# A change to a kernel

A Trainium2 kernel in raw Bass. Each change is traced through the code before it is run; then its result is given, and at the end why.

## The inputs

From the reference program:

~~~python
kernel_name = 'mk_gnn_preln_d2_gnn_r8_5f0a21'
~~~

The reference program's inputs, by name, type and shape:

~~~text
x: float32 [1250, 512]
src: int32 [20000]
dst: int32 [20000]
edge_type_2: int32 [20000]
node_vec1: float32 [1250, 1]
L0_gnn_f_w1: float32 [64, 16]
L0_gnn_f_b1: float32 [16]
L0_gnn_f_w2: float32 [16, 16]
L0_gnn_f_b2: float32 [16]
L0_gnn_s1_w: float32 [4, 16, 512]
L0_gnn_s1_b: float32 [4, 512]
L0_gnn_b1_w: float32 [4, 16, 512]
L0_gnn_b1_b: float32 [4, 512]
L0_gnn_wq: float32 [4, 512, 512]
L0_gnn_bq: float32 [4, 512]
L0_gnn_wk: float32 [4, 512, 512]
L0_gnn_bk: float32 [4, 512]
L0_gnn_wv: float32 [4, 512, 512]
L0_gnn_bv: float32 [4, 512]
L0_gnn_wo: float32 [4, 512, 512]
L0_gnn_bo: float32 [4, 512]
L0_gnn_s2_w: float32 [4, 16, 512]
L0_gnn_s2_b: float32 [4, 512]
L0_gnn_b2_w: float32 [4, 16, 512]
L0_gnn_b2_b: float32 [4, 512]
L0_gnn_m_w1: float32 [4, 512, 512]
L0_gnn_m_b1: float32 [4, 512]
L0_gnn_m_w2: float32 [4, 512, 512]
L0_gnn_m_b2: float32 [4, 512]
L1_gnn_basis1: float32 [30, 512, 512]
L1_gnn_att1: float32 [2, 30]
L1_gnn_gate_w1: float32 [2, 512, 1]
L1_gnn_root1: float32 [512, 512]
L1_gnn_bias1: float32 [512]
L1_gnn_basis2: float32 [30, 512, 512]
L1_gnn_att2: float32 [2, 30]
L1_gnn_gate_w2: float32 [2, 512, 1]
L1_gnn_root2: float32 [512, 512]
L1_gnn_bias2: float32 [512]
~~~

## The kernel

This version passes the check below. Parts that the changes do not touch are left out, as marked.

~~~python
import math
import concourse.bass as bass
from concourse import mybir
from contextlib import ExitStack
def gnn_kernel(nc, x_in, src, dst, edge_type, noise,
               f_w1, f_b1, f_w2, f_b2, s1_w, s1_b, b1_w, b1_b, wq, bq, wk, bk, wv, bv, wo, bo,
               s2_w, s2_b, b2_w, b2_b, m_w1, m_b1, m_w2, m_b2,
               basis1, att1, gate_w1, root1, bias1, basis2, att2, gate_w2, root2, bias2, out,
               edge_table, x_lat, score_bias, adj, rel_w, h_rgcn):
    fp32, f32r, bf16, f16 = mybir.dt.float32, mybir.dt.float32r, mybir.dt.bfloat16, mybir.dt.float16
    i32, i16 = mybir.dt.int32, mybir.dt.int16
    ALU, ACT, AX = mybir.AluOpType, mybir.ActivationFunctionType, mybir.AxisListType
    N, D = x_in.shape
    E = src.shape[0]
    T = 125
    NT = N // T
    W = 2 * T
    NP = N // W
    LAYERS = wq.shape[0]
    C = f_w2.shape[0]
    F2 = f_w1.shape[0]
    H = D // 128
# ... lines 23 to 29 left out
    EC = -(-E // 128)
    EF = E // 128
    assert EC == EF + 1
    NB = 2 * NT
    GE = 256
    NG = (EC * 128 + NB * (GE - 1)) // GE
    TC = NG * GE // 128
    R, B = att1.shape
    QL = 8
    SORT_BATCH = 8
    Q = D // 4
    ctx = ExitStack()
    with ctx:
# ... lines 43 to 81 left out
        v_hi = m("v_hi", [T, NT, D], f32r)
        v_lo = m("v_lo", [T, NT, D], f32r)
# ... lines 84 to 95 left out
        mod3 = [[m(f"{n}_mod{h}", [96, D], f32r) for n in ("scale", "bias")] for h in range(2)]
        x_first = m("x_first", [T, 2, D])
        m = Map(SCRATCH)
        wk_hi = m("wk_hi", [128, 4, D], f32r)
        wk_lo, wk_raw = with_raw(m, "wk_lo", [128, 4, D])
        wq_hi = m("wq_hi", [128, 4, D], f32r)
        wq_lo, wq_raw = with_raw(m, "wq_lo", [128, 4, D])
        wv_hi = m("wv_hi", [128, 4, D], f32r)
        wv_lo, wv_raw = with_raw(m, "wv_lo", [128, 4, D])
        x_second = m("x_second", [T, 2, D])
        yt = [m(f"yt{i}", [T, 2, D]) for i in range(2)]
        yT_hi, yT_lo = [], []
# ... lines 108 to 110 left out
        bv3 = m("bv3", [128, D], f32r)
# ... lines 112 to 159 left out
        wr_hi, wr_lo, wr_raw = (wk_hi, wv_hi, wq_hi), (wk_lo, wv_lo, wq_lo), (wk_raw, wv_raw, wq_raw)
# ... lines 161 to 216 left out
        group_no = m("group_no", [1, NG])
# ... lines 218 to 225 left out
        assert m.at <= W_OUT, (m.at, W_OUT)
        m = Map(PLACE_AT)
        group_ge = m("group_ge", [1, NG, NB])
        m = Map(W_OUT)
        w_out = [m(f"w_out{i}", [128, D]) for i in range(4)]
        m = Map(SCRATCH)
        x0 = [m(f"x0{i}", [T, 2, D]) for i in range(NP)]
        z1 = m("z1", [C, N])
        z2 = m("z2", [C, N])
        assert m.at <= SCRATCH + 4 * 4 * 4 * D
        m = Map(SCRATCH + 4 * 4 * 4 * D)
# ... lines 237 to 243 stand in the diff
        cnt0 = [m(f"cnt0{i}", [T, SW]) for i in range(2)]
        count_t = [m(f"count_t{i}", [T, NB, T], i16) for i in range(2)]
        m.at = max(m.at, SORT_END)
        group_tile = m("group_tile", [1, NG], i32)
        table = m("table", [128, TC, 2])
        assert m.at <= W_OUT
        PS = ctx.enter_context(nc.psum_tensor("PS", [128, 8, 512], fp32))
        class Signal:
            def __init__(self, name, setup=0, layer=0, unit=1):
                self.sem = ctx.enter_context(nc.semaphore(name))
                self.setup, self.layer, self.unit = setup, layer, unit
        def value(s, where, i):
            if isinstance(where, str):
                return ({"setup": 0, "final": s.setup + LAYERS * s.layer}[where] + i + 1) * s.unit
            return where * (s.layer * s.unit) + (s.setup + i + 1) * s.unit
        def wait(eng, s, where, i):
            eng.wait_ge(s.sem, value(s, where, i))
        x_loaded = [Signal(f"x_loaded{p}", 2 if p < NP - 1 else 1, 1 if p < NP - 1 else 2, 32) for p in range(NP)]
        x_stored = [Signal(f"x_stored{p}", 1, 1, 32) for p in range(NP)]
        var_ready = Signal("var_ready")
        rstd_ready = Signal("rstd_ready")
        NORMS = [("setup", 0), ("setup", 1)]
# ... lines 266 to 280 left out
        w_in = [Signal("w_in_k_o", 2, 2, 16), Signal("w_in_1_v", 1, 2, 16), Signal("w_in_2_q", 1, 2, 16)]
# ... lines 282 to 292 left out
        v_ps = Signal("v_ps", 0, 10)
# ... lines 294 to 296 left out
        v_hi_done = Signal("v_hi_done", 0, 10)
        v_lo_done = Signal("v_lo_done", 0, 10)
# ... lines 299 to 333 left out
        basis_in = [plain(f"basis_in{i}") for i in range(3)]
        w_stored = [plain(f"w_stored{i}") for i in range(4)]
# ... lines 336 to 365 left out
        def qkv_bank(s, i):
            return 4 + QKV_GROUPS.index((s, i)) % 4
        def qkv_bank_free(eng, s, i, lay):
            n = QKV_GROUPS.index((s, i))
            if n < 2:
                wait(eng, y_ready, lay, -1)
            elif n < 4:
                wait(eng, yT_lo_done, lay, -1)
            else:
                wait(eng, QKV_GROUPS[n - 4][0], lay, QKV_GROUPS[n - 4][1])
# ... lines 376 to 386 left out
            return 2 * (p - 1) + a
# ... lines 388 to 405 stand in the diff
        def _(sp):
# ... lines 407 to 410 left out
            def load_w(index, w, raw, s):
                sp.dma_start(raw[:], w[index, :, :].rearrange("(c p) d -> p c d", p=128)).then_inc(w_in[s].sem, 16)
# ... lines 413 to 421 stand in the diff
            def load_adj(n):
                for r0, r1 in ROWS:
                    sp.dma_start(adj16[n % 2][r0:r1, :, :], adj[n % NT, r0:r1, :, :]).then_inc(r_adj_in[n % 2], 16)
# ... lines 425 to 438 left out
            for b, a in enumerate((bk, bq, m_b1)):
                sp.dma_start(rows_all[LAYERS * H * b:LAYERS * H * (b + 1), :],
                             a.rearrange("l (c p) -> (l c) p", p=128)).then_inc(fw_in, 16)
            for l, a in enumerate((gate_w1, gate_w2)):
                r0 = 4 * LAYERS * H - 2 * R * 4 + R * 4 * l
                sp.dma_start(rows_all[r0:r0 + R * 4, :],
                             a.rearrange("r (c p) a -> (r c) (p a)", p=128)).then_inc(fw_in, 16)
            sp.wait_ge(att_zeroed, 2)
# ... lines 447 to 475 stand in the diff
                    load_x(1, x_second)
                    load_bv(0)
                for r0, r1 in ROWS:
                    sp.dma_start(adj[t, r0:r1, :, :], count_t[t % 2][r0:r1, :, :]).then_inc(adj_stored[t % 2], 16)
# ... lines 480 to 487 stand in the diff
                sp.wait_ge(sbias_stored[i], 32 * NT // 2)
            for lay in range(LAYERS):
# ... lines 490 to 492 left out
                if lay == 0:
# ... lines 494 to 496 left out
                    load_x(3, x_second)
                for p in range(NP):
                    wait(sp, x_stored[p], lay, -1)
# ... lines 500 to 506 left out
                for p in range(NP):
                    for a in range(2):
                        if p == 0 and a == 0:
                            wait(sp, k_ps, lay, 4 * NP - 1)
                        if p == 1 and a == 0:
                            wait(sp, v_ps, lay, 2 * NP - 1)
# ... lines 513 to 533 left out
                if last:
# ... lines 535 to 541 left out
                    for p in range(NP):
                        sp.wait_ge(r_x1_ready, p + 1)
                        for r0, r1 in ROWS:
                            sp.dma_start(pair_rows(x_lat, p)[r0:r1, :, :], xr[p][r0:r1, :, :]).then_inc(x_stored[p].sem, 16)
# ... lines 546 to 552 left out
                for p in range(NP):
                    wait(sp, x_done, lay, 2 * p + 1)
                    for r0, r1 in ROWS:
                        sp.dma_start(pair_rows(x_lat, p)[r0:r1, :, :], x_res[p][r0:r1, :, :])\
                            .then_inc(x_stored[p].sem, 16)
# ... lines 558 to 563 left out
            for p in range(NP):
                wait(sp, x_stored[p], "final", -1)
            sp.wait_ge(r_h_ready, NP)
            load_adj(1)
            for l in range(2):
# ... lines 569 to 572 left out
                for t in range(NT):
# ... lines 574 to 577 left out
                    if l:
# ... lines 579 to 581 left out
                        sp.dma_start(xres[t % 2][:], x_lat[T * t:T * (t + 1), :]).then_inc(r_xres_in[t % 2], 16)
# ... lines 583 to 588 left out
        def _(pool):
# ... lines 590 to 592 left out
            for l in range(2):
                pool.memset(att_z[l][:], 0.0).then_inc(att_zeroed, 1)
# ... lines 595 to 635 left out
            def cond_low():
                pool.wait_ge(count_zero, 1)
                pool.wait_ge(cond_hi, 1)
                pool.tensor_tensor(cond3[32:32 + C, :], z2[:], cond3[0:C, :].bitcast(fp32), ALU.subtract).then_inc(cond_ready, 1)
# ... lines 640 to 652 left out
            for p in range(2):
                inv_std("setup", p)
# ... lines 655 to 666 left out
        def _(pe):
            def relation_steps(first, count):
                for step in range(first, first + count):
                    n, row = divmod(step, 16)
                    load, q = divmod(step, QL)
                    if row == 0 and n >= 2:
# ... lines 673 to 680 stand in the diff
                for j, (c0, cn) in enumerate(CH):
                    z = pe.matmul(PS[0:C, j, 0:cn], weights[:], inputs[:, c0:c0 + cn], start=True, stop=True)
# ... lines 683 to 687 left out
            pe.wait_ge(att_in, 16 * 2 * R * 4)
            relation_steps(0, STEPS_FIRST)
            step = STEPS_FIRST
            relation_steps(step, STEPS_RANK // 2)
            step += STEPS_RANK // 2
# ... lines 693 to 697 left out
            relation_steps(step, STEPS_RANK // 2)
            step += STEPS_RANK // 2
            for b in range(SORT_BATCHES):
# ... lines 701 to 705 left out
                                  start=(c == 0), stop=(c == EC - 1))
                g.then_inc(sort_used, 1)
# ... lines 708 to 716 stand in the diff
                b = n % 2
                pe.wait_ge(hot_ready, n + 1)
                if n >= 2:
                    pe.wait_ge(group_out, n - 1)
                for h in range(2):
                    for j in range(3):
# ... lines 723 to 730 stand in the diff
                if t >= 2:
                    pe.wait_ge(cnt1_ready, t - 1)
                for k in range(NT):
# ... lines 734 to 742 stand in the diff
                for b in range(2):
# ... lines 744 to 750 left out
            def attention_mods(lay, p, a):
# ... lines 752 to 756 left out
                mods(p, a, mod3[0], 0)
# ... lines 758 to 798 left out
            def rows(bank, a, x_hi, x_lo, w_hi, w_lo, row3, before=None):
                o = PS[0:T, bank, :]
                n = slice(T * a, T * (a + 1))
                for k in range(4):
                    if before:
                        before(k)
                    pe.matmul(o, x_hi[:, k, n], w_hi[:, k, :], start=(k == 0), stop=False)
                    pe.matmul(o, x_hi[:, k, n], w_lo[:, k, :], start=False, stop=False)
                    g = pe.matmul(o, x_lo[:, k, n], w_hi[:, k, :], start=False, stop=(row3 is None and k == 3))
                if row3 is not None:
                    if before:
                        before(4)
                    g = pe.matmul(o, ones_r[:, 0:T], row3[:], start=False, stop=True)
                return g
# ... lines 813 to 825 left out
            pe.wait_ge(basis_out, NW)
            for a in range(2):
                first_mods(0, a)
            for a in range(2):
# ... lines 830 to 835 stand in the diff
                        attention_mods(lay, p + 1, 0)
# ... lines 837 to 841 left out
                    for c in range(4):
                        qkv_bank_free(pe, k_lo_done, 4 * p + c, lay)
                        columns(qkv_bank(k_lo_done, 4 * p + c), c, wk_hi, wk_lo, yT_hi[s], yT_lo[s],
# ... lines 845 to 849 left out
                    for c in range(4):
                        qkv_bank_free(pe, q_done, 4 * p + c, lay)
                        columns(qkv_bank(q_done, 4 * p + c), c, wq_hi, wq_lo, yT_hi[s], yT_lo[s],
                                lo_ready).then_inc(q_ps.sem, 1)
                    if p + 1 < NP:
                        attention_transposed(lay, p + 1, 0)
# ... lines 856 to 866 stand in the diff
                    wait(pe, q_lo_done, lay, i)
# ... lines 868 to 870 left out
                    for x, (q_t, k_t) in enumerate(((q_hi, k_hi), (q_hi, k_lo), (q_lo, k_hi))):
# ... lines 872 to 875 left out
                def turn(i, a):
# ... lines 877 to 881 left out
                    else:
                        wait(pe, v_lo_done, lay, 2 * NP - 1)
# ... lines 884 to 887 left out
                def values(i, half):
# ... lines 889 to 894 left out
                    for k in range(5 * half, 5 * half + 5):
                        for x, (v_t, p_t) in enumerate(((v_hi, pT_hi[s]), (v_hi, pT_lo[s]), (v_lo, pT_hi[s]))):
# ... lines 897 to 899 left out
                        g.then_inc(o_ps.sem, 1)
# ... lines 901 to 906 stand in the diff
                            values(i - 2, a)
                def out_proj(p, a):
# ... lines 909 to 911 left out
                    rows(mlp_bank(x_added, 2 * p + a), a, oT_hi[p % 2], oT_lo[p % 2], wo_hi, wo_lo,
# ... lines 913 to 922 left out
                def second_layer(p):
# ... lines 924 to 926 left out
                    for a in range(2):
                        mlp_bank_free(pe, x_done, 2 * p + a, lay)
                        rows(mlp_bank(x_done, 2 * p + a), a, hT_hi, hT_lo, w2_hi, w2_lo, b23,
# ... lines 930 to 1028 left out
        def _(act):
            def w_high(hi, raw, s, where, i):
                wait(act, w_in[s], where, i)
                act.activation(hi[:], raw[:], ACT.Copy).then_inc(w_hi_done.sem, 1)
            for p in range(NP):
                for r0, r1 in ROWS:
                    act.dma_start(x0[p][r0:r1, :, :], pair_rows(x_in, p)[r0:r1, :, :])\
                        .then_inc(x_loaded[p].sem, 16)
            def node_sums():
                for i in range(NT):
                    p, a = divmod(i, 2)
                    if a == 0:
                        wait(act, x_loaded[p], "setup", 0)
                    if i >= 2:
                        act.wait_ge(x_sums, i - 1)
                    act.activation(sq_junk[a][:], x0[p][:, a, :], ACT.Copy, accum_out=xsum[0:T, i:i + 1]).then_inc(x_sums, 1)
                act.wait_ge(x_sums, NT)
                act.activation(xneg[0:T, :], xsum[0:T, :], ACT.Copy, scale=-1.0 / D).then_inc(x_sums, 1)
                act.wait_ge(x_sums, NT + 1)
                for i in range(NT):
                    if i >= 2:
                        act.wait_ge(x_sums, NT + i)
                    act.activation(sq_junk[i % 2][:], x0[i // 2][:, i % 2, :], ACT.Square, bias=xneg[0:T, i:i + 1],
                                   accum_out=xsq[0:T, i:i + 1]).then_inc(x_sums, 1)
            def node_relu():
                act.wait_ge(x_scaled, 1)
                for p in range(NP):
                    for a in range(2):
                        i = 2 * p + a
# ... lines 1058 to 1078 stand in the diff
            act.activation(ph[:], ph[:], ACT.Sin, scale=2.0 * math.pi).then_inc(sin_done, 1)
            store_weights(1)
            act.wait_ge(bias_cols_ps, 1)
            act.activation(cols_all[:].rearrange("p b c -> p (b c)"), PS[:, 3, 0:4 * LAYERS * H], ACT.Copy).then_inc(cols_out, 1)
            act.wait_ge(z1_ps, 1)
            act.activation(fb[:, 2:3], fb[:, 0:1], ACT.Copy, scale=-1.0).then_inc(z1_exp, 1)
            act.wait_ge(z1_exp, 1)
            for j, (c0, cn) in enumerate(CH):
# ... lines 1087 to 1089 left out
            act.wait_ge(z1_exp, 2)
            act.activation(z2[:], z2[:], ACT.Ln, bias=1.0).then_inc(z1_exp, 1)
# ... lines 1092 to 1105 stand in the diff
                if n >= 2:
# ... lines 1107 to 1131 stand in the diff
                               PS[:, bank + a, 0:4 * T].rearrange("p (c t) -> p c t", c=4), ACT.Copy)\
                    .then_inc(yT_hi_done.sem, 1)
# ... lines 1134 to 1140 stand in the diff
                n = NP * l + p
                act.wait_ge(r_hT_ps, 2 * n + a + 1)
                if p >= 2:
                    act.wait_ge(r_mm_ps, 6 * (n - 1))
                elif l == 0:
                    for q in range(p, p + 2):
                        wait(act, x_stored[q], LAYERS - 1, 0)
                act.activation(rT_hi[p % 2][:, :, T * a:T * (a + 1)],
                               PS[:, TURN_BANK + a, 0:4 * T].rearrange("p (c t) -> p c t", c=4), ACT.Copy)\
# ... lines 1150 to 1157 left out
            for lay in range(LAYERS):
                last = lay + 1 == LAYERS
                def q_high(i):
                    if i >= 4:
                        wait(act, s_ps, lay, 2 * (i - 4) + 1)
# ... lines 1163 to 1168 stand in the diff
                        wait(act, k_ps, lay, 4 * p + c)
                        act.activation(k_hi[:, c, cols], PS[:, qkv_bank(k_lo_done, 4 * p + c), 0:W],
                                       ACT.Identity, bias=cols_all[:, 0, H * lay + c:H * lay + c + 1]).then_inc(k_hi_done.sem, 1)
                    for c in range(4):
                        wait(act, q_ps, lay, 4 * p + c)
                        act.activation(q_raw[:, c, cols], PS[:, qkv_bank(q_done, 4 * p + c), 0:W],
# ... lines 1175 to 1178 left out
                    for a in range(2):
                        if p + 1 < NP and a == 0:
# ... lines 1181 to 1189 stand in the diff
                    u = 2 * i + a
                    wait(act, negmax_ready, lay, u)
                    act.activation(prob[u % 3][:], prob[u % 3][:], ACT.Exp, bias=neg_max[0:T, u % 4:u % 4 + 1],
                                   scale=SCALE, accum_out=den[0:T, u % 4:u % 4 + 1]).then_inc(exp_done.sem, 1)
                def normalise_rest(i, a):
                    u = 2 * i + a
                    wait(act, inv_ready, lay, u)
                    act.activation(prob[u % 3][:, SPLIT:N], prob[u % 3][:, SPLIT:N], ACT.Copy,
                                   scale=inv_den[0:T, u % 4:u % 4 + 1]).then_inc(rest_normed.sem, 1)
                def pT_high(i, a):
# ... lines 1200 to 1204 left out
                    act.activation(pT_hi[i % 2][:, 0:8, n].rearrange("p (b c) t -> p b c t", b=2),
                                   PS[0:T, 3:5, 0:4 * T].rearrange("p b (c t) -> p b c t", c=4), ACT.Copy)
                    act.activation(pT_hi[i % 2][:, 8:10, n],
                                   PS[0:T, 5, 0:2 * T].rearrange("p (c t) -> p c t", c=2), ACT.Copy)\
                        .then_inc(pT_hi_done.sem, 1)
                def head_out(i):
                    p, h = divmod(i, 4)
                    wait(act, o_ps, lay, i)
                    act.activation(q_raw[:, h, W * p:W * (p + 1)], PS[:, 6 + i % 2, 0:W], ACT.Copy)\
                        .then_inc(o_done.sem, 1)
                def o_high(p):
# ... lines 1216 to 1220 left out
                    act.activation(oT_hi[p % 2][:], q_raw[:, :, W * p:W * (p + 1)], ACT.Copy)\
                        .then_inc(oT_hi_done.sem, 1)
                for i in range(4 * NP):
# ... lines 1224 to 1229 stand in the diff
                            q_high(i + 1)
                    if i >= 2:
                        head_out(i - 2)
                    if i >= 4 * NP - 4:
                        k = i - (4 * NP - 4)
                        if k == 0:
                            wait(act, w_in[0], *(("setup", 1) if lay == 0 else (lay - 1, 1)))
                            wait(act, masked, lay, 8 * NP - 9)
                        act.activation(wo_hi[:, k, :], wo_raw[:, k, :], ACT.Copy).then_inc(w_hi_done.sem, 1)
# ... lines 1239 to 1243 left out
                w_high(w1_hi, w1_raw, 1, lay, 0)
                o_high(2)
                head_out(4 * NP - 1)
                w_high(w2_hi, w2_raw, 2, lay, 0)
# ... lines 1248 to 1277 left out
            def adj_high(n):
# ... lines 1279 to 1281 left out
                act.activation(adj_hi[n % 2][:], adj16[n % 2][:], ACT.Copy).then_inc(r_adj_hi, 1)
            for l in range(2):
                for p in range(NP):
                    for a in range(2):
# ... lines 1286 to 1295 left out
                        act.activation(self_term[:, tile, :], PS[0:T, TERM_BANK + 2, :], ACT.Copy).then_inc(r_self_out, 1)
# ... lines 1297 to 1303 left out
                    if p == 3:
                        if l == 0:
                            wait(act, x_stored[3], LAYERS - 1, 0)
# ... lines 1307 to 1317 left out
        def _(v):
# ... lines 1319 to 1323 left out
            def norm_stats(x, *norm):
                n = NORMS.index(norm)
                s = n % 4
                for a in range(2):
                    last = v.bn_stats(bn[0:T, a, :], x[:, a, :])
                link(last)
                v.memset(wait_slot[0:1, 0:1], 0.0)
                for a in range(2):
                    last = v.bn_aggr(mv[0:T, s, 2 * a:2 * a + 2], bn[0:T, a, :])
                link(last)
                v.tensor_scalar(var_eps[0:T, s, :], mv[0:T, s, 1:4:2], EPS, None, ALU.add).then_inc(var_ready.sem, 1)
# ... lines 1335 to 1372 left out
            v.tensor_tensor(own[:], cum[:, :, EC - 1], cum_before[:], ALU.subtract).then_inc(own_ready, 1)
# ... lines 1374 to 1403 left out
            v.wait_ge(sort_used, SORT_BATCHES)
# ... lines 1405 to 1446 left out
            v.wait_ge(count_added, NG)
            def split_mods(where, i, mod):
                wait(v, mod_raw_in, where, i)
                for b in range(2):
                    v.tensor_copy(mod[b][32:32 + C, :], mod_raw[b][0:C, :])
                    last = v.tensor_copy(mod[b][0:C + 1, :], mod_raw[b][0:C + 1, :])
                link(last)
                for b in range(2):
                    last = v.tensor_tensor(mod[b][64:64 + C + 1, :], mod_raw[b][0:C + 1, :],
                                           mod[b][0:C + 1, :].bitcast(fp32), ALU.subtract)
                last.then_inc(mod_ready.sem, 1)
            def w_low(hi, lo, raw, where, i):
                wait(v, w_hi_done, where, i)
                v.tensor_tensor(lo[:], raw[:], hi[:].bitcast(fp32), ALU.subtract).then_inc(w_lo_done.sem, 1)
# ... lines 1461 to 1473 left out
            def yT_low(lay, i, a, hi, lo, bank):
                wait(v, yT_hi_done, lay, i)
                n = slice(T * a, T * (a + 1))
                v.tensor_tensor(lo[:, :, n], PS[:, bank + a, 0:4 * T].rearrange("p (c t) -> p c t", c=4),
                                hi[:, :, n].bitcast(fp32), ALU.subtract).then_inc(yT_lo_done.sem, 1)
# ... lines 1479 to 1494 left out
            for t in range(NT):
# ... lines 1496 to 1506 left out
                    last = v.tensor_scalar(part(cnt1[t % 2]), ps, 1.0, None, ALU.max)
# ... lines 1508 to 1529 stand in the diff
                n = NP * l + p
                v.wait_ge(r_hT_hi, 2 * n + a + 1)
                c = slice(T * a, T * (a + 1))
                v.tensor_tensor(rT_lo[p % 2][:, :, c], PS[:, TURN_BANK + a, 0:4 * T].rearrange("p (c t) -> p c t", c=4),
                                rT_hi[p % 2][:, :, c].bitcast(fp32), ALU.subtract).then_inc(r_hT_lo, 1)
            def node_moments(p):
# ... lines 1536 to 1541 left out
                norm_stats(xr[p], *norm)
# ... lines 1543 to 1548 left out
            for l in range(2):
                gw = cols_all[:, 3, R * 4 * l:R * 4 * (l + 1)].rearrange("p (r c) -> p c r", c=4)
                link(v.tensor_copy(gw_hl[l][:, :, 0:R], gw))
                v.tensor_tensor(gw_hl[l][:, :, R:2 * R], gw, gw_hl[l][:, :, 0:R].bitcast(fp32), ALU.subtract)
            for lay in range(LAYERS):
                last_layer = lay + 1 == LAYERS
                def q_low(i):
                    wait(v, q_hi_done, lay, i)
# ... lines 1557 to 1562 stand in the diff
                        norm = (lay, "attention", p)
                    elif lay == 0:
                        norm = ("setup", p)
                    if norm:
                        x = (x_first, x_second)[p % 2]
                    modulate(lay, attention_y(p, a), a, yt[p % 2], 0, x, norm)
                def attention_yT_low(p, a):
                    yT_low(lay, attention_y(p, a), a, yT_hi[p % 2], yT_lo[p % 2], 2)
                for p in range(NP):
                    cols = slice(W * p, W * (p + 1))
                    if p + 1 < NP:
                        if p:
                            if lay == 0:
                                wait(v, x_loaded[p + 1], lay, -1 if p + 1 < 4 else 0)
                            elif p + 1 == 4:
                                wait(v, x_loaded[4], lay, 0)
                            norm_stats((x_first, x_second)[(p + 1) % 2], lay, "attention", p + 1)
                        attention_modulate(p + 1, 0)
                    for c in range(4):
                        wait(v, k_hi_done, lay, 4 * p + c)
                        v.scalar_tensor_tensor(k_lo[:, c, cols], PS[:, qkv_bank(k_lo_done, 4 * p + c), 0:W],
                                               cols_all[:, 0, H * lay + c:H * lay + c + 1], k_hi[:, c, cols].bitcast(fp32),
                                               ALU.add, ALU.subtract).then_inc(k_lo_done.sem, 1)
                    if p + 1 < NP:
                        attention_modulate(p + 1, 1)
                    if p == 0:
                        wait(v, bv_in, lay, -1)
                        split_row(bv3, raw_a[32:33, :], 32).then_inc(bv_ready.sem, 1)
                    if p == 1:
                        for c in (k_hi, k_lo):
                            v.memset(c[:, :, N:SW].bitcast(fp32), 0.0)
                        split_mods(lay, 0, mod3[1])
                    if p == 4:
                        if not last_layer:
                            split_mods(lay, 1, mod3[0])
                        q_low(0)
                        q_low(1)
                    if 1 <= p < NP - 1:
                        wait(v, v_ps, lay, 2 * p - 1)
# ... lines 1602 to 1612 stand in the diff
                    p, u = i // 4, 2 * i + a
# ... lines 1614 to 1632 left out
                def pT_low(i, a):
# ... lines 1634 to 1636 left out
                    v.tensor_tensor(pT_lo[i % 2][:, 0:8, n].rearrange("p (b c) t -> p b c t", b=2),
                                    PS[0:T, 3:5, 0:4 * T].rearrange("p b (c t) -> p b c t", c=4),
                                    pT_hi[i % 2][:, 0:8, n].rearrange("p (b c) t -> p b c t", b=2).bitcast(fp32), ALU.subtract)
                    v.tensor_tensor(pT_lo[i % 2][:, 8:10, n], PS[0:T, 5, 0:2 * T].rearrange("p (c t) -> p c t", c=2),
                                    pT_hi[i % 2][:, 8:10, n].bitcast(fp32), ALU.subtract).then_inc(pT_lo_done.sem, 1)
# ... lines 1642 to 1647 stand in the diff
                        if a == 0 and 2 <= i + 1 < 4 * NP:
                            q_low(i + 1)
                    if i >= 4 * NP - 4:
                        k = i - (4 * NP - 4)
                        wait(v, w_hi_done, lay, k)
                        v.tensor_tensor(wo_lo[:, k, :], wo_raw[:, k, :], wo_hi[:, k, :].bitcast(fp32),
                                        ALU.subtract).then_inc(w_lo_done.sem, 1)
                def o_low(p):
                    wait(v, oT_hi_done, lay, p)
                    v.tensor_tensor(oT_lo[p % 2][:], q_raw[:, :, W * p:W * (p + 1)], oT_hi[p % 2][:].bitcast(fp32),
                                    ALU.subtract).then_inc(oT_lo_done.sem, 1)
                def add_attention(p, a):
                    if a == 0:
                        wait(v, x_loaded[p], lay, 0 if p < NP - 1 else 1)
# ... lines 1662 to 1664 left out
                def mlp_stats(p):
                    wait(v, x_added, lay, 2 * p + 1)
                    norm_stats(x_c[p], lay, "mlp", p)
# ... lines 1668 to 1673 left out
                def add_mlp(p, a):
                    wait(v, w2_ps, lay, 2 * p + a)
                    if a == 0 and p in (2, 3) and not last_layer:
                        wait(v, x_stored[p - 2], lay, 0)
# ... lines 1678 to 1744 left out
            for l in range(2):
                for p in range(NP):
                    for a in range(2):
# ... lines 1748 to 1755 left out
                        v.tensor_tensor(g, PS[0:T, GATE_BANK, 2 * R:3 * R], g, ALU.add).then_inc(r_gate_exp, 1)
# ... lines 1757 to 1777 left out
                for t in range(NT):
# ... lines 1779 to 1784 left out
                    if l == 0:
# ... lines 1786 to 1788 left out
                        if t in SPLIT_AT:
                            w = SPLIT_AT.index(t)
                            w_low(wr_hi[w], wr_lo[w], wr_raw[w], "final", w)
# ... lines 1792 to 1797 left out
_INS = ['x', 'src', 'dst', 'edge_type_2', 'node_vec1',
# ... lines 1799 to 1802 left out
        'L1_gnn_basis1', 'L1_gnn_att1', 'L1_gnn_gate_w1', 'L1_gnn_root1', 'L1_gnn_bias1',
# ... lines 1804 to 1810 stand in the diff
    import concourse.bacc as _bacc
# ... lines 1812 to 1819 left out
    for i, (shape, dtype) in enumerate(_OUTS):
# ... lines 1821 to 1828 left out
~~~

## The check

Each version is built for the chip and then run in the instruction-level simulator with its race detector on. The run must end, and the outputs must be finite and agree with the reference within bounds. A version can fail by a data race, a semaphore race, a deadlock, NaN or inf, wrong values, a read of memory that it has not written, or a refusal by the build. The simulator fills memory that was never written with NaN and refuses most reads of bytes that still belong to an earlier tile.

## Change 1, to the kernel above

~~~diff
--- before.py
+++ after.py
@@ -237,7 +237,7 @@
         basis_t = [m(f"basis_t{i}", [4 * B, QL, D]) for i in range(3)]
         assert m.at <= TOP
         m = Map(TOP)
-        att_z = [m(f"att_z{l}", [4 * B, 15 + 128]) for l in range(2)]
+        att_z = [m(f"att_z{l}", [4 * B, 24 + 32]) for l in range(2)]
         m = Map(COUNT_END)
         csum = [m(f"csum{i}", [T, NT, T]) for i in range(2)]
         cnt1 = [m(f"cnt1{i}", [T, SW]) for i in range(2)]
@@ -388,18 +388,17 @@
         def mlp_y(p, a):
             return 8 + 2 * p + a
         SORT_BATCHES = -(-EC // SORT_BATCH)
-        STEPS_FIRST, STEPS_RANK = 2 * QL, 4 * QL
-        STEPS_COUNT = STEPS_FIRST + STEPS_RANK + 3 * SORT_BATCHES // 2
-        STEPS_BIAS = STEPS_COUNT + NG
-        LOADS_BEFORE = STEPS_BIAS // QL + 3
-        STEPS_TILE = 10
+        STEPS_FIRST, STEPS_RANK = 2 * QL, 2 * QL
+        QUADS_SORT = [b for b in range(SORT_BATCHES) if b % 10 not in (0, 3, 6)]
+        QUADS_COUNT = [n for n in range(NG) if n % 8 in (1, 4, 7)]
         ROWS = ((0, 112), (112, T))
         CH = ((0, 418), (418, 416), (834, 416))
         NW = 2 * (Q // 16)
         NL = 2 * (Q // QL)
         SPLIT_AT = (3, 5, 7)
         AGG_BANK, GATE_BANK, TERM_BANK, TURN_BANK = (5, 0), 1, 2, 6
-        assert STEPS_BIAS == QL * (NL - NT) and STEPS_COUNT // 16 == 4
+        QUADS_BIAS = (16 * NW - STEPS_FIRST - STEPS_RANK) // 4 - len(QUADS_SORT) - len(QUADS_COUNT)
+        assert 0 <= QUADS_BIAS <= NT
         def pair_rows(a, p):
             return a[W * p:W * (p + 1), :].rearrange("(a t) d -> t a d", t=T)
         @block.sync
@@ -413,9 +412,9 @@
             def load_x(p, x):
                 for r0, r1 in ROWS:
                     sp.dma_start(x[r0:r1, :, :], pair_rows(x_lat, p)[r0:r1, :, :]).then_inc(x_loaded[p].sem, 16)
-            weights = [(rel_w[l, 0, :, :], rel_w[l, 1, :, :], root) for l, root in enumerate((root1, root2))]
             def load_r(l, n):
-                sp.dma_start(wr_raw[n][:], weights[l][n].rearrange("(c p) d -> p c d", p=128)).then_inc(w_in[n].sem, 16)
+                w = rel_w[l, :, n, :, :] if n < R else (root1, root2)[l].rearrange("(c p) d -> p c d", p=128)
+                sp.dma_start(wr_raw[n][:], w).then_inc(w_in[n].sem, 16)
             def load_input(p):
                 for r0, r1 in ROWS:
                     sp.dma_start(xr[p][r0:r1, :, :], pair_rows(x_in, p)[r0:r1, :, :]).then_inc(r_x_in[p], 16)
@@ -447,29 +446,34 @@
             for l, att in enumerate((att1, att2)):
                 for r in range(R):
                     for ii in range(4):
-                        col = 15 + 64 * r + 16 * ii
+                        col = 24 + 4 * r + ii
                         sp.dma_start(att_z[l][ii:4 * B:4, col:col + 1],
                                      att[r, :].rearrange("(b a) -> b a", a=1)).then_inc(att_in, 16)
             def load_bases(n):
                 l, q0 = divmod(n * QL, Q)
                 if n >= 3:
                     sp.wait_ge(basis_used, n - 2)
-                rows = (basis1, basis2)[l].rearrange("b (i q) d -> (b i) q d", q=Q)
-                sp.dma_start(basis_t[n % 3][:], rows[:, q0:q0 + QL, :]).then_inc(basis_in[n % 3], 16)
-            for n in range(LOADS_BEFORE):
+                rows = (basis1, basis2)[l].rearrange("b (i q k t) d -> (b i) q k t d", i=4, k=4, t=4)
+                t = q0 % 16 // 4
+                sp.dma_start(basis_t[n % 3][:].rearrange("p (k t) d -> p k t d", k=4),
+                             rows[:, q0 // 16, :, t:t + 2, :]).then_inc(basis_in[n % 3], 16)
+            for n in range(NL):
                 load_bases(n)
-            BASES_AT = {0: (25,), 1: (26,), 2: (27,), 3: (28, 29), 4: (30,), 5: (31,)}
-            assert LOADS_BEFORE == 25 and NL == 32
-            for t in range(NT):
-                sp.wait_ge(count_t_done, t + 1)
-                if t == 0:
+                if n == 6:
+                    for p in range(NP):
+                        sp.wait_ge(h0_ready, p + 1)
+                        for r0, r1 in ROWS:
+                            sp.dma_start(pair_rows(x_lat, p)[r0:r1, :, :], x0[p][r0:r1, :, :]).then_inc(x_stored[p].sem, 16)
+                if n == NL - 6:
                     for p in range(NP):
                         wait(sp, x_stored[p], "setup", 0)
                     sp.wait_ge(cond_ready, 1)
                     load_w(0, wk, wk_raw, 0)
                     load_x(0, x_first)
                     load_w(0, wq, wq_raw, 2)
-                if t == 8:
+            for t in range(NT):
+                sp.wait_ge(count_t_done, t + 1)
+                if t == max(QUADS_BIAS - 1, 0):
                     sp.wait_ge(basis_used, NL)
                     load_mods(0, ((s1_w, s1_b), (b1_w, b1_b)))
                     load_w(0, wv, wv_raw, 1)
@@ -480,8 +484,6 @@
                 sp.wait_ge(sbias_ready, t + 1)
                 for r0, r1 in ROWS:
                     sp.dma_start(score_bias[t, r0:r1, :], cnt0[t % 2][r0:r1, :]).then_inc(sbias_stored[t % 2], 16)
-                for n in BASES_AT.get(t, ()):
-                    load_bases(n)
             wait(sp, w_lo_done, "setup", 0)
             load_w(0, wo, wo_raw, 0)
             for i in range(2):
@@ -673,8 +675,10 @@
                         pe.wait_ge(basis_out, n - 1)
                     if q == 0:
                         pe.wait_ge(basis_in[load % 3], 16 * (load // 3 + 1))
-                    g = pe.matmul(PS[:, 6 + n % 2, :], att_z[n // (NW // 2)][:, 15 - row:143 - row],
-                                  basis_t[load % 3][:, q, :], start=(row == 0), stop=(row == 15))
+                    turn, quad = row // 4, row % 4
+                    g = pe.matmul(PS[32 * quad:32 * (quad + 1), 6 + n % 2, :],
+                                  att_z[n // (NW // 2)][:, 24 - 8 * turn:56 - 8 * turn],
+                                  basis_t[load % 3][:, 2 * quad + turn % 2, :], start=(turn == 0), stop=(turn == 3))
                     if q == QL - 1:
                         g.then_inc(basis_used, 1)
             def hidden(weights, inputs, done):
@@ -708,9 +712,9 @@
                 if b == 12:
                     pe.wait_ge(silu_done, 1)
                     hidden(fw2, z1, z2_ps)
-                fill = 1 + b % 2
-                relation_steps(step, fill)
-                step += fill
+                if b in QUADS_SORT:
+                    relation_steps(step, 4)
+                    step += 4
             pe.wait_ge(cond_hi, 1)
             pe.wait_ge(cols_out, 1)
             for n in range(NG):
@@ -723,8 +727,9 @@
                         g = pe.matmul(PS[0:T, 3 * b + j, 0:SB], dst_hot[b][:, h, 0:T],
                                       src_hot[b][:, h, SB * j:SB * (j + 1)], start=(h == 0), stop=(h == 1))
                 g.then_inc(count_ps, 1)
-                relation_steps(step, 1)
-                step += 1
+                if n in QUADS_COUNT:
+                    relation_steps(step, 4)
+                    step += 4
             pe.wait_ge(group_out, NG)
             for t in range(NT):
                 pe.wait_ge(csum_ready, t + 1)
@@ -734,9 +739,9 @@
                     g = pe.transpose(PS[0:T, 3 * (t % 2) + k // 4, T * (k % 4):T * (k % 4 + 1)],
                                      csum[t % 2][:, k, :], ident[0:T, 0:T])
                 g.then_inc(csumT_ps, 1)
-                steps = min(STEPS_TILE, 16 * NW - step)
-                relation_steps(step, steps)
-                step += steps
+                if t < QUADS_BIAS:
+                    relation_steps(step, 4)
+                    step += 4
             assert step == 16 * NW
             def mods(p, a, mod, bank):
                 nodes = cond3[:, W * p + T * a:W * p + T * (a + 1)]
@@ -830,6 +835,10 @@
                 first_transposed(0, a)
             for lay in range(LAYERS):
                 last = lay + 1 == LAYERS
+                def value_rows(p, a):
+                    qkv_bank_free(pe, v_lo_done, 2 * p + a, lay)
+                    rows(qkv_bank(v_lo_done, 2 * p + a), a, yT_hi[p % 2], yT_lo[p % 2], wv_hi, wv_lo,
+                         bv3).then_inc(v_ps.sem, 1)
                 for p in range(NP):
                     s = p % 2
                     if p + 1 < NP:
@@ -856,11 +865,9 @@
                     if p == 0:
                         wait(pe, w_lo_done, *qkv_weight(lay, "v"))
                         wait(pe, bv_ready, lay, 0)
-                    for a in range(2):
-                        qkv_bank_free(pe, v_lo_done, 2 * p + a, lay)
-                        rows(qkv_bank(v_lo_done, 2 * p + a), a, yT_hi[s], yT_lo[s], wv_hi, wv_lo,
-                             bv3).then_inc(v_ps.sem, 1)
                     if p + 1 < NP:
+                        for a in range(2):
+                            value_rows(p, a)
                         attention_transposed(lay, p + 1, 1)
                 def scores(i, a):
                     h = i % 4
@@ -901,6 +908,8 @@
                 for i in range(4 * NP):
                     for a in range(2):
                         scores(i, a)
+                        if i == 0:
+                            value_rows(NP - 1, a)
                         if i >= 1:
                             turn(i - 1, a)
                         if i >= 2:
@@ -1058,21 +1067,15 @@
                         h = act.activation(x0[p][:, a, :], x0[p][:, a, :], ACT.Relu, bias=xnmr[0:T, i:i + 1],
                                            scale=xrstd[0:T, i:i + 1])
                     h.then_inc(h0_ready, 1)
-                for p in range(NP):
-                    act.wait_ge(h0_ready, p + 1)
-                    for r0, r1 in ROWS:
-                        act.dma_start(pair_rows(x_lat, p)[r0:r1, :, :], x0[p][r0:r1, :, :])\
-                            .then_inc(x_stored[p].sem, 16)
             def store_weights(n):
                 l, q0 = divmod(16 * n, Q)
                 act.wait_ge(basis_used, 2 * n + 2)
                 if n >= 4:
-                    act.wait_ge(w_stored[n % 4], 32 * (n // 4))
+                    act.wait_ge(w_stored[n % 4], 16 * (n // 4))
                 act.activation(w_out[n % 4][:], PS[:, 6 + n % 2, :], ACT.Copy).then_inc(basis_out, 1)
                 act.wait_ge(basis_out, n + 1)
-                for r in range(R):
-                    act.dma_start(rel_w[l, r, :, :].rearrange("(i q) d -> i q d", q=Q)[:, q0:q0 + 16, :],
-                                  w_out[n % 4][64 * r:64 * (r + 1), :]).then_inc(w_stored[n % 4], 16)
+                act.dma_start(rel_w[l, q0:q0 + 16, :, :, :].rearrange("q r i d -> (q r i) d"), w_out[n % 4][:])\
+                    .then_inc(w_stored[n % 4], 16)
             node_sums()
             store_weights(0)
             act.wait_ge(phase, 6)
@@ -1092,14 +1095,24 @@
             act.wait_ge(z1_exp, 3)
             act.activation(z2[:], z2[:], ACT.Exp, scale=-1.0).then_inc(z1_exp, 1)
             node_relu()
-            store_weights(2)
-            store_weights(3)
+            steps_done = [STEPS_FIRST + STEPS_RANK, 2]
+            def steps_follow(steps):
+                steps_done[0] += steps
+                if steps_done[0] >= 16 * (steps_done[1] + 1) + 4:
+                    store_weights(steps_done[1])
+                    steps_done[1] += 1
+            for b in range(13):
+                if b in QUADS_SORT:
+                    steps_follow(4)
             act.wait_ge(z2_ps, 1)
             for j, (c0, cn) in enumerate(CH):
                 for r0 in (0, 64):
                     act.activation(cond3[r0:r0 + C, c0:c0 + cn], PS[0:C, j, 0:cn], ACT.Identity, bias=fb[:, 1:2])
                 z = act.activation(z2[:, c0:c0 + cn], PS[0:C, j, 0:cn], ACT.Identity, bias=fb[:, 1:2])
             z.then_inc(cond_hi, 1)
+            for b in range(13, SORT_BATCHES):
+                if b in QUADS_SORT:
+                    steps_follow(4)
             for n in range(NG):
                 b = n % 2
                 act.wait_ge(count_ps, n + 1)
@@ -1107,25 +1120,26 @@
                     act.wait_ge(count_added, n - 1)
                 act.activation(count_add[b][:].rearrange("p (j s) -> p j s", j=3), PS[0:T, 3 * b:3 * b + 3, 0:SB], ACT.Copy)\
                     .then_inc(group_out, 1)
-                if (STEPS_COUNT + n) % 16 == 0:
-                    store_weights((STEPS_COUNT + n) // 16 - 1)
-            for p in range(NP):
-                wait(act, x_stored[p], "setup", 0)
+                if n in QUADS_COUNT:
+                    steps_follow(4)
             act.wait_ge(count_added, NG)
-            WEIGHTS_AT = {0: 10, 2: 11, 4: 12, 5: 13, 7: 14, 8: 15}
             for t in range(NT):
                 if t >= 2:
                     act.wait_ge(adj_stored[t % 2], 32 * (t // 2))
                 act.activation(count_t[t % 2][:], count[:, :, T * t:T * (t + 1)], ACT.Copy).then_inc(count_t_done, 1)
                 act.wait_ge(cnt1_ready, t + 1)
                 act.activation(cnt1[t % 2][:, 0:N], cnt1[t % 2][:, 0:N], ACT.Ln).then_inc(ln_done, 1)
+                if t == 1:
+                    w_high(wk_hi, wk_raw, 0, "setup", 0)
                 if t == 3:
-                    w_high(wk_hi, wk_raw, 0, "setup", 0)
-                if t == 5:
                     w_high(wq_hi, wq_raw, 2, "setup", 0)
-                if t in WEIGHTS_AT:
-                    store_weights(WEIGHTS_AT[t])
-            w_high(wv_hi, wv_raw, 1, "setup", 0)
+                if t == 7:
+                    w_high(wv_hi, wv_raw, 1, "setup", 0)
+                if t < QUADS_BIAS:
+                    steps_follow(4)
+            while steps_done[1] < NW:
+                store_weights(steps_done[1])
+                steps_done[1] += 1
             def yT_high(lay, i, a, dst_t, bank):
                 wait(act, yT_ps, lay, i)
                 act.activation(dst_t[:, :, T * a:T * (a + 1)],
@@ -1134,7 +1148,7 @@
             for a in range(2):
                 yT_high(0, attention_y(0, a), a, yT_hi[0], 6)
             for i in range(4):
-                act.wait_ge(w_stored[i], 32 * (NW // 4))
+                act.wait_ge(w_stored[i], 16 * (NW // 4))
             for i in range(2):
                 act.wait_ge(adj_stored[i], 32 * NT // 2)
             def nodes_high(l, p, a):
@@ -1163,6 +1177,10 @@
                     p, h = divmod(i, 4)
                     wait(act, q_done, lay, i)
                     act.activation(q_hi[:, h, :], q_raw[:, h, W * p:W * (p + 1)], ACT.Copy).then_inc(q_hi_done.sem, 1)
+                def value_high(p, a):
+                    wait(act, v_ps, lay, 2 * p + a)
+                    act.activation(v_hi[:, 2 * p + a, :], PS[0:T, qkv_bank(v_lo_done, 2 * p + a), :],
+                                   ACT.Copy).then_inc(v_hi_done.sem, 1)
                 for p in range(NP):
                     cols = slice(W * p, W * (p + 1))
                     for c in range(4):
@@ -1181,9 +1199,8 @@
                             if p >= 1:
                                 wait(act, v_ps, lay, 2 * p - 1)
                             yT_high(lay, attention_y(p + 1, 0), 0, yT_hi[(p + 1) % 2], 2)
-                        wait(act, v_ps, lay, 2 * p + a)
-                        act.activation(v_hi[:, 2 * p + a, :], PS[0:T, qkv_bank(v_lo_done, 2 * p + a), :],
-                                       ACT.Copy).then_inc(v_hi_done.sem, 1)
+                        if p + 1 < NP:
+                            value_high(p, a)
                     if p + 1 < NP:
                         yT_high(lay, attention_y(p + 1, 1), 1, yT_hi[(p + 1) % 2], 2)
                 def exponentials(i, a):
@@ -1224,6 +1241,8 @@
                     for a in range(2):
                         if i >= 1:
                             pT_high(i - 1, a)
+                        if i == 0:
+                            value_high(NP - 1, a)
                         exponentials(i, a)
                         normalise_rest(i, a)
                         if a == 0 and 2 <= i + 1 < 4 * NP:
@@ -1508,22 +1527,24 @@
                 last.then_inc(cnt1_ready, 1)
                 if t:
                     add_log(t - 1)
-                if t == 2:
+                if t == 1:
                     wait(v, x_loaded[0], "setup", 1)
                     norm_stats(x_first, "setup", 0)
+                if t == 2:
+                    w_low(wk_hi, wk_lo, wk_raw, "setup", 0)
                 if t == 4:
-                    w_low(wk_hi, wk_lo, wk_raw, "setup", 0)
-                if t == 6:
                     w_low(wq_hi, wq_lo, wq_raw, "setup", 1)
-            split_mods("setup", 0, mod3[0])
-            wait(v, x_loaded[1], "setup", 1)
-            norm_stats(x_second, "setup", 1)
+                if t == 7:
+                    split_mods("setup", 0, mod3[0])
+                if t == 8:
+                    w_low(wv_hi, wv_lo, wv_raw, "setup", 2)
+                    wait(v, x_loaded[1], "setup", 1)
+                    norm_stats(x_second, "setup", 1)
             for a in range(2):
                 modulate(0, attention_y(0, a), a, yt[0], 4, x_first, ("setup", 0))
             add_log(NT - 1)
             for a in range(2):
                 yT_low(0, attention_y(0, a), a, yT_hi[0], yT_lo[0], 6)
-            w_low(wv_hi, wv_lo, wv_raw, "setup", 2)
             for i in range(2):
                 v.wait_ge(sbias_stored[i], 32 * NT // 2)
             def nodes_low(l, p, a):
@@ -1557,6 +1578,10 @@
                     p, h = divmod(i, 4)
                     v.tensor_tensor(q_lo[:, h, :], q_raw[:, h, W * p:W * (p + 1)], q_hi[:, h, :].bitcast(fp32),
                                     ALU.subtract).then_inc(q_lo_done.sem, 1)
+                def value_low(p, a):
+                    wait(v, v_hi_done, lay, 2 * p + a)
+                    v.tensor_tensor(v_lo[:, 2 * p + a, :], PS[0:T, qkv_bank(v_lo_done, 2 * p + a), :],
+                                    v_hi[:, 2 * p + a, :].bitcast(fp32), ALU.subtract).then_inc(v_lo_done.sem, 1)
                 def attention_modulate(p, a):
                     norm, x = None, None
                     if p >= 2:
@@ -1602,11 +1627,10 @@
                     if p + 1 < NP:
                         attention_yT_low(p + 1, 0)
                     for a in range(2):
-                        wait(v, v_hi_done, lay, 2 * p + a)
                         if lay and (p, a) in ((0, 1), (1, 1), (2, 1)):
                             wait(v, x_stored[p + 2], lay, -1)
-                        v.tensor_tensor(v_lo[:, 2 * p + a, :], PS[0:T, qkv_bank(v_lo_done, 2 * p + a), :],
-                                        v_hi[:, 2 * p + a, :].bitcast(fp32), ALU.subtract).then_inc(v_lo_done.sem, 1)
+                        if p + 1 < NP:
+                            value_low(p, a)
                     if p + 1 < NP:
                         attention_yT_low(p + 1, 1)
                 def masking(i, a):
@@ -1642,6 +1666,8 @@
                 for i in range(4 * NP):
                     for a in range(2):
                         masking(i, a)
+                        if i == 0:
+                            value_low(NP - 1, a)
                         if i >= 1:
                             pT_low(i - 1, a)
                         inverse(i, a)
@@ -1804,7 +1830,7 @@
         'L1_gnn_basis2', 'L1_gnn_att2', 'L1_gnn_gate_w2', 'L1_gnn_root2', 'L1_gnn_bias2']
 _OUTS = [((1250, 512), 'float32')]
 _SCRATCH = [("edge_table", (25088, 2)), ("x_lat", (1250, 512)), ("score_bias", (10, 125, 1254)),
-            ("adj", (10, 125, 20, 125), "int16"), ("rel_w", (2, 2, 512, 512)),
+            ("adj", (10, 125, 20, 125), "int16"), ("rel_w", (2, 128, 2, 4, 512)),
             ("h_rgcn", (1250, 512))]
 def kernel(**inputs):
     import numpy as _np
~~~

### Trace

1. Hunks in order.
- `att_z` goes from 143 to 56 columns.
- The step constants become `QUADS_*`.
- `load_r` reads `rel_w[l, :, n, :, :]`.
- Att columns move to `24 + 4 * r + ii`.
- `load_bases` reads in (k t) order. All `NL` loads come before the `t` loop; x0 stores come at `n == 6`, and the wk, x_first, wq loads at `n == NL - 6`. The wv/mods/x_second block moves to `t == 4`.
- The relation matmul writes `PS[32*quad:32*(quad+1), 6 + n % 2]`.
- Quads are issued in sort, count and bias loops.
- `value_rows(NP-1, a)` moves behind `scores(0, a)`, with matching ACT and Vector moves.
- ACT loses its x stores, and `store_weights` makes one DMA, so `w_stored` counts by 16.
- Setup `w_high`, `w_low`, `split_mods` and `norm_stats` move earlier.
- `rel_w` becomes (2, 128, 2, 4, 512).

2. Sizes. `edge_table` 25088 fits NG = 98, with EC = 157 and SORT_BATCHES = 20. With D = 512, Q = 128, NW = 16 and NL = 32. QUADS_SORT has 7 of each 10, so 14. QUADS_COUNT has 12 * 3 plus n = 97, so 37. QUADS_BIAS = (256 - 32) / 4 - 14 - 37 = 5. Steps are 32 + 56 + 148 + 20 = 256, so both asserts hold.

3. Does the new matmul give the right rows? For turn 0..3 the slice starts at 24, 16, 8, 0 and ends at 56, 48, 40, 32, inside 56 columns. Att column 24 + 4r + i lands at output row 8*turn + 4r + i, so the partition is 32*quad + 8*turn + 4r + i = 8q + 4r + i with q = 4*quad + turn. The load puts k, t at index 2k + (t - t0); the matmul reads `2 * quad + turn % 2`. Rows 0..7 are turns 0 and 1 on an even load (t0 = 0), rows 8..15 turns 2 and 3 on an odd one (t0 = 2). These agree.

4. Are four interleaved groups in one bank safe? `start=(turn == 0)` clears has_written. The Trainium skill's PSUM page gives the zero region as bank times written quadrants and calls groups in different quadrants independent. Each quad is one quadrant. Output starts 0/32/64/96 are legal column tiles by the TensorE page. All 128 partitions are written before ACT copies.

5. Layout in DRAM. `"q r i d -> (q r i) d"` matches 8q + 4r + i and is contiguous. `load_r` takes partition q, chunk i, which is matrix row 128i + q, the same as the root's `"(c p) d -> p c d"`. The source (b i) merges because stride D*D equals 4*Q*D. `w_stored`: four stores per slot, 64 = `16 * (NW // 4)`. Reuse at n = 4 waits 16. No other printed wait uses the old 32.

6. att_z initialisation: the memset covers the full tile, `att_zeroed` 2 precedes the DMAs, and 16 DMAs give 256 = `16 * 2 * R * 4`. Closed.

7. ACT against PE, early part. `store_weights(1)` needs basis_used 4, which is 32 steps, now reached only after the second RANK half. Lines 693 to 697 lie between. `sin_done` precedes that store on ACT, and `cols_out` is waited for only after the sort. The contents of 693 to 697 are left out; nothing printed closes a loop.

8. Sort quads: b = 1, 2, 4, 5, 7, 8, 9, 11, 12 take steps to 68. Store 2 falls at ACT count 52 and needs 48 steps; store 3 at 68 needs 64. PE step 64 (group 4) waits basis_out 3, which is store 2, not blocked by it. z2_ps comes at b = 12 before its quad, and needs no store 3. Sort ends at 88, store 4 at 84. Group 5 at 80 needs store 3. Counting ends at 236 with store 13 (threshold 228) done. Group 15 at 240 needs basis_out 14, satisfied. Store 14 comes at t = 1 (244) and needs 240 steps, reached at PE t = 0. Store 15 is in the final `while`, needing 256 steps, reached at t = 4.

9. SP against PE. Load 6 needs basis_used 4. Then SP waits h0_ready while PE has loads 0..6, that is 56 steps. ACT's `node_relu` comes after stores 0, 1 and z1 and waits for `x_scaled`, none of which needs load 7 or later, so it advances. At n = 26 SP has basis_used 24 (192 steps, about count group 68) and waits cond_ready. Pool's `cond_low` needs cond_hi (before ACT's count loop) and count_zero. Its call is left out; if it came after Pool's part in counting, PE would stop at step 216. The printed lines do not show that. Load 31 needs 232 steps, inside counting.

10. SP `t` loop. At t = 4 it waits basis_used 32; PE reaches it at its own t = 4 after csum_ready 5 and cnt1_ready 3. ACT at t = 5 needs adj_stored[1] 64, from t = 1 and 3. At t = 6 it needs adj_stored[0] 96, which SP issues right after its block. No cycle.

11. Overlays. wk and wq lie over x0, z1, z2. SP waits x_stored for all five and cond_ready (last z2 reader) before loading. ACT's removed x_stored waits are covered by `w_in`, which follows those SP waits. wv, x_second and bv3 lie over basis_t, loaded after basis_used NL. x_first now arrives during counting. The sort and count maps with printed bounds end by `W_OUT`, while its full placement is left out; the old t = 0 load already coexisted with w_out traffic.

12. Signals. `w_high` order wk t=1, wq t=3, wv t=7 gives w_hi_done 1, 2, 3; Vector waits at t = 2, 4, 8. mod_raw and x_second are requested at SP t = 4, before Vector's t = 7 and 8. ACT posts Ln(t) before each `w_high`, and Vector posts cnt1_ready before each `w_low`, so neither starves the other.

13. Moved V of p = 4. With k, q, v order the groups are 48 and 49, banks 4 and 5; scores are taken to be in 0..2. `turn(0, a)` at i = 1 uses 3..5, and the printed `wait(pe, v_lo_done, lay, 2 * NP - 1)` orders it. ACT runs `value_high` before `exponentials`; Vector runs `masking`, `value_low`, then `inverse`. PE runs `scores(0,0)`, `value_rows(4,0)`, `scores(0,1)`. No cycle, and increments stay in order 8, 9.

14. Does anything overwrite yT[0], wv or bv3 before that late read? SP's bias loads for p = 1 onward wait `v_ps, lay, 2 * NP - 1`; those for p = 0 wait k_ps only. The prob tiles written by `masking(0, a)` have an address in left-out lines. This stays the riskiest overlay, with no printed line showing a clash.

15. Weighing. The relation algebra, counts and queues close. Riskiest new access is the late `value_rows(NP - 1, a)`, closed for banks by turn's `v_lo_done` wait. The hidden placement of prob and of Pool's `cond_low` leaves some risk of a race or a deadlock. The forecast is a pass.

Verdict before the run: it passes the check (chance of passing: 72 in 100).

### Result

The version passed the check.

## Why change 1 passed

A near version deadlocked:

~~~text
DeadlockException: Deadlock detected!
simulate(): machine quiescent with 29 timeline(s) still parked — deadlock:
  core 0 I-18230: parked on SemWait { wait: SyncWait { sync_type: semaphore, id: 121, ant_name: Some("w_in_1_v"), wait_mode: sem_ge_imm, wait_value: Some(16), wait_reg: None }, receive_overhead_ns: 8 }
  core 0 I-21899: parked on SemWait { wait: SyncWait { sync_type: semaphore, id: 113, ant_name: Some("mod_raw_in"), wait_mode: sem_ge_imm, wait_value: Some(64), wait_reg: None }, receive_overhead_ns: 7 }
[cut]
~~~

From that version to this one:

~~~diff
--- before.py
+++ after.py
@@ -391,5 +391,5 @@
         STEPS_FIRST, STEPS_RANK = 2 * QL, 2 * QL
         QUADS_SORT = [b for b in range(SORT_BATCHES) if b % 10 not in (0, 3, 6)]
-        QUADS_COUNT = [n for n in range(NG) if n % 3 == 1]
+        QUADS_COUNT = [n for n in range(NG) if n % 8 in (1, 4, 7)]
         ROWS = ((0, 112), (112, T))
         CH = ((0, 418), (418, 416), (834, 416))
~~~

The most fragile place is the setup `t` loop, where three queues depend on `QUADS_BIAS`. SP loads the modulation tensors and `wv` at `t == max(QUADS_BIAS - 1, 0)`. ACT needs `wv` at its `t == 7`, and Vector needs the modulation tensors at its `t == 7`. SP's trip `t` first waits `count_t_done` for `t + 1`.

`n % 8 in (1, 4, 7)` gives 37 count quads, so `QUADS_BIAS` is 56 - 14 - 37 = 5. SP issues the loads at t = 4. In that trip it waits for `count_t_done` 5, which ACT posts before its trip 7, and for `basis_used` 32, which PE reaches in its own trip 4.

The near version's `n % 3 == 1` gives 33 quads, so `QUADS_BIAS` is 9 and the loads fall at t = 8. SP then needs `count_t_done` 9, but ACT stands in trip 7 with 8 posted. The message fits: the wait on `w_in_1_v` for 16 is ACT's `w_high(wv_hi, wv_raw, 1, "setup", 0)`, and the one on `mod_raw_in` for 64 is Vector's `split_mods("setup", 0, mod3[0])`. SP's own wait is not in the printed part, so its place in the cycle is read from the code.

The rule comes from the code: the load trip must not come after the trip that consumes it. `0 <= QUADS_BIAS <= NT` does not enforce this, since 9 satisfies it.

The trace in hindsight. Step 2 fixed the deciding number (5), and steps 10 and 12 used it: SP's block at t = 4, Vector's needs at t = 7 and 8. Recounting 14, 37, 5 and 256, the store thresholds and the `w_stored` totals gives the same figures. The trace did not set ACT's `w_in_1_v` wait at t = 7 against SP's load trip, nor note how narrowly `QUADS_BIAS` decides it, and it named the late `value_rows` as the riskiest access. Steps 7, 9, 11, 13 and 14 rested partly on left-out lines: 693 to 697, the call of `cond_low`, the full placement map, the order of `QKV_GROUPS` and the score banks, and the prob tiles. The pass settles those doubts for the simulator; nothing here was run on a chip.

To carry over. When a load's loop trip is computed from a tunable count and its consumers sit at fixed trips, compute that trip and compare it with each consumer's trip through the semaphore that gates the loading queue; an assert on the count's range may not cover this.
